# Output projection: the identity matrix kept in SBUF from the attention phase, and the residual load split in two and reordered among the attention and weight loads

A Trainium2 kernel in raw Bass, reviewed for correctness before it was run.

## The reference

~~~python
import numpy as np
import jax
import jax.numpy as jnp
def _softmax(x, axis=-1):
    return jax.nn.softmax(x, axis=axis)
def _gelu(x):
    return jax.nn.gelu(x, approximate=True)
def _silu(x):
    return jax.nn.silu(x)
def _sigmoid(x):
    return jax.nn.sigmoid(x)
def _layernorm(x, axis=-1, eps=1e-05):
    m = jnp.mean(x, axis=axis, keepdims=True)
    v = jnp.var(x, axis=axis, keepdims=True)
    return (x - m) / jnp.sqrt(v + eps)
def _scatter_add(tgt, idx, src, axis=0):
    return tgt.at[idx].add(src)
def _segment_sum(src, seg, n):
    return jax.ops.segment_sum(src, seg, n)
kernel_name = 'mk_seq_preln_d1_jaxref_r4_17151c'
def setup_inputs(seed: int=0):
    np.random.seed(seed)
    _w = jnp.asarray
    def _L0_attn_setup():
        import jax, jax.numpy as jnp
        import numpy as np
        DIM_MODEL = 512
        DQK = 64
        DV = 64
        NUM_HEADS = 32
        NUM_GROUPS = 8
        H_PER_G = NUM_HEADS // NUM_GROUPS
        ROPE_THETA = 10000.0
        RMS_EPS = 1e-06
        def _rope(x):
            d = x.shape[-1]
            s = x.shape[-2]
            inv_freq = 1.0 / ROPE_THETA ** (jnp.arange(0, d, 2, dtype=jnp.float32) / d)
            ang = jnp.arange(s, dtype=jnp.float32)[:, None] * inv_freq[None, :]
            cos, sin = (jnp.cos(ang), jnp.sin(ang))
            x1, x2 = (x[..., :d // 2], x[..., d // 2:])
            return jnp.concatenate([x1 * cos - x2 * sin, x2 * cos + x1 * sin], axis=-1)
        key = jax.random.key(seed)
        k1, k2, k3 = jax.random.split(key, 3)
        b, s = (2, 512)
        concat = NUM_HEADS * DQK + NUM_GROUPS * (DQK + DV)
        x = jax.random.normal(k1, (b, s, DIM_MODEL), dtype=jnp.float32)
        w_in = jax.random.normal(k2, (concat, DIM_MODEL), dtype=jnp.float32) * DIM_MODEL ** (-0.5)
        w_out = jax.random.normal(k3, (DIM_MODEL, NUM_HEADS * DV), dtype=jnp.float32) * (NUM_HEADS * DV) ** (-0.5)
        rms_w = jnp.ones((DIM_MODEL,), dtype=jnp.float32)
        return {'x': x, 'w_in': w_in, 'w_out': w_out, 'rms_w': rms_w}
    _L0_attn_in = _L0_attn_setup()
    def _L0_ffn_setup():
        import jax, jax.numpy as jnp
        import numpy as np
        D_MODEL = 512
        D_EXPERT = 2048
        EPS = 1e-08
        def ternary_quant(w):
            scale = jnp.mean(jnp.abs(w)) + EPS
            q = jnp.clip(jnp.round(w / scale), -1.0, 1.0) * scale
            return w + jax.lax.stop_gradient(q - w)
        key = jax.random.key(seed)
        k_x, k_up, k_gate, k_down = jax.random.split(key, 4)
        std_in = 1.0 / np.sqrt(D_MODEL)
        std_exp = 1.0 / np.sqrt(D_EXPERT)
        return {'x': jax.random.normal(k_x, (4, 512, D_MODEL), dtype=jnp.float32), 'W_up': jax.random.normal(k_up, (D_EXPERT, D_MODEL), dtype=jnp.float32) * std_in, 'W_gate': jax.random.normal(k_gate, (D_EXPERT, D_MODEL), dtype=jnp.float32) * std_in, 'W_down': jax.random.normal(k_down, (D_MODEL, D_EXPERT), dtype=jnp.float32) * std_exp}
    _L0_ffn_in = _L0_ffn_setup()
    _d = {'L0_attn_x': _L0_attn_in['x'], 'L0_attn_w_in': _L0_attn_in['w_in'], 'L0_attn_w_out': _L0_attn_in['w_out'], 'L0_attn_rms_w': _L0_attn_in['rms_w'], 'L0_ffn_W_up': _L0_ffn_in['W_up'], 'L0_ffn_W_gate': _L0_ffn_in['W_gate'], 'L0_ffn_W_down': _L0_ffn_in['W_down']}
    _x0 = _d['L0_attn_x']
    _d['L0_attn_x'] = jax.random.normal(jax.random.fold_in(jax.random.key(seed), 1), (1, 2048, 512), dtype=_x0.dtype)
    del _x0
    return _d
def reference(L0_attn_x, L0_attn_w_in, L0_attn_w_out, L0_attn_rms_w, L0_ffn_W_up, L0_ffn_W_gate, L0_ffn_W_down):
    def _L0_attn_ref(x, w_in, w_out, rms_w):
        import jax, jax.numpy as jnp
        import numpy as np
        DIM_MODEL = 512
        DQK = 64
        DV = 64
        NUM_HEADS = 32
        NUM_GROUPS = 8
        H_PER_G = NUM_HEADS // NUM_GROUPS
        ROPE_THETA = 10000.0
        RMS_EPS = 1e-06
        def _rope(x):
            d = x.shape[-1]
            s = x.shape[-2]
            inv_freq = 1.0 / ROPE_THETA ** (jnp.arange(0, d, 2, dtype=jnp.float32) / d)
            ang = jnp.arange(s, dtype=jnp.float32)[:, None] * inv_freq[None, :]
            cos, sin = (jnp.cos(ang), jnp.sin(ang))
            x1, x2 = (x[..., :d // 2], x[..., d // 2:])
            return jnp.concatenate([x1 * cos - x2 * sin, x2 * cos + x1 * sin], axis=-1)
        b, s, _ = x.shape
        y = x * jax.lax.rsqrt(jnp.mean(x * x, axis=-1, keepdims=True) + RMS_EPS) * rms_w
        y = jnp.einsum('bsm,cm->bsc', y, w_in)
        cq = NUM_HEADS * DQK
        ck = NUM_GROUPS * DQK
        q, k, v = (y[..., :cq], y[..., cq:cq + ck], y[..., cq + ck:])
        q = q.reshape(b, s, NUM_GROUPS, H_PER_G, DQK).transpose(0, 2, 3, 1, 4)
        k = k.reshape(b, s, NUM_GROUPS, DQK).transpose(0, 2, 1, 3)[:, :, None]
        v = v.reshape(b, s, NUM_GROUPS, DV).transpose(0, 2, 1, 3)[:, :, None]
        q = _rope(q)
        k = _rope(k)
        qk = jnp.einsum('bghsd,bgxpd->bghsp', q, k) * DQK ** (-0.5)
        causal = jnp.tril(jnp.ones((s, s), dtype=bool))
        qk = jnp.where(causal, qk, -jnp.inf)
        attn = jax.nn.softmax(qk, axis=-1)
        o = jnp.einsum('bghsp,bgxpd->bghsd', attn, v)
        o = o.transpose(0, 3, 1, 2, 4).reshape(b, s, NUM_HEADS * DV)
        y = jnp.einsum('bsc,mc->bsm', o, w_out)
        return x + y
    def _L0_ffn_ref(x, W_up, W_gate, W_down):
        import jax, jax.numpy as jnp
        import numpy as np
        D_MODEL = 512
        D_EXPERT = 2048
        EPS = 1e-08
        def ternary_quant(w):
            scale = jnp.mean(jnp.abs(w)) + EPS
            q = jnp.clip(jnp.round(w / scale), -1.0, 1.0) * scale
            return w + jax.lax.stop_gradient(q - w)
        wu = ternary_quant(W_up)
        wg = ternary_quant(W_gate)
        wd = ternary_quant(W_down)
        up = jnp.einsum('bsd,ed->bse', x, wu)
        gate = jnp.einsum('bsd,ed->bse', x, wg)
        hidden = jax.nn.silu(up) * gate
        return jnp.einsum('bse,de->bsd', hidden, wd)
    x = L0_attn_x
    x = x + _L0_attn_ref(_layernorm(x, axis=-1), L0_attn_w_in, L0_attn_w_out, L0_attn_rms_w)
    x = x + _L0_ffn_ref(_layernorm(x, axis=-1), L0_ffn_W_up, L0_ffn_W_gate, L0_ffn_W_down)
    return x
_drawn_inputs = setup_inputs
def setup_inputs(seed=0):
    import zlib
    import numpy as np
    out = dict(_drawn_inputs(seed))
    spreads = {'L0_attn_rms_w': (1.0, 0.6)}
    factors = {}
    for name, (base, spread) in spreads.items():
        noise = np.random.default_rng([zlib.crc32(name.encode()), seed]).standard_normal(out[name].shape)
        drawn = base * np.exp(spread * noise) if base else spread * noise
        out[name] = jnp.asarray(drawn.astype(out[name].dtype))
    for name, factor in factors.items():
        out[name] = (out[name] * factor).astype(out[name].dtype)
    return out
~~~

## The kernel before

This version passed the check below.

Parts that the change does not touch are left out, as marked.

~~~python
import math
from contextlib import ExitStack
import numpy as np
import concourse.bass as bass
from concourse import mybir
F32 = mybir.dt.float32
F16 = mybir.dt.float16
ALU = mybir.AluOpType
ACT = mybir.ActivationFunctionType
AX = mybir.AxisListType
P = 128
S = 2048
D = 512
KT = D // P
TT = S // P
DH = 64
GROUPS = 8
HG = 4
GC = HG * DH + 2 * DH
C = HG * GROUPS * DH
CT = C // P
CHUNK = 512
TPC = CHUNK // P
NCH = S // CHUNK
E = 2048
ET = E // P
NW = D * E // P
NQ = 4
QC = C // NQ
QN = NW // NQ
LN_EPS = 1e-5
RMS_EPS = 1e-6
Q_EPS = 1e-8
W_SCALE = 256.0
M_SCALE = 16.0
SCALE = DH ** -0.5
VW = DH + 1 + DH + 1
VU = 2 * DH + 1
def normalise(nc, x, rms_w, resid_dram, yh, yl, ident, ahead):
    x_v = x[0].rearrange("(n p) d -> p n d", p=P)
    r_v = resid_dram.rearrange("(n p) d -> p n d", p=P)
    with ExitStack() as ctx:
        sb = lambda name, shape, dt: ctx.enter_context(nc.sbuf_tensor(name, shape, dt))
        sem = lambda name: ctx.enter_context(nc.semaphore(name))
        rmsw = sb("rmsw", [P, D], F32)
        xin = sb("xin", [P, TT, D], F32)
        stats = sb("n_stats", [P, 2, TPC, 6], F32)
        mv = sb("n_mv", [P, 2, TPC, 2], F32)
# ... lines 49 to 57 left out
        pt = ctx.enter_context(nc.psum_tensor("n_pt", [P, TPC, KT, P], F32))
        ident_in = sem("n_ident_in")
        rmsw_in = sem("n_rmsw_in")
        x_in = [sem(f"n_x_in{i}") for i in range(NCH)]
# ... lines 62 to 80 left out
        def _(sp):
            for c in range(NCH):
                sp.dma_start(xin[:, tiles(c), :], x_v[:, tiles(c), :]).then_inc(x_in[c], 16)
                if c == 0:
                    sp.dma_start(ident[:, :], ahead[0][1]).then_inc(ident_in, 16)
                    sp.dma_start(rmsw[:, :], rms_w.rearrange("(a d) -> a d", a=1).to_broadcast([P, D]))\
                        .then_inc(rmsw_in, 16)
            for to, source in ahead[1:]:
                sp.dma_start(to, source).then_inc(ahead_in, 16)
            for b in range(NCH):
                sp.wait_ge(z_ready, TPC * (b + 1))
                sp.dma_start(r_v[:, tiles(b), :], xin[:, tiles(b), :]).then_inc(z_out, 16)
            sp.wait_ge(z_out, 16 * NCH)
            sp.wait_ge(ahead_in, 16 * (len(ahead) - 1))
# ... lines 95 to 172 left out
        def _(pe):
            pe.wait_ge(ident_in, 16)
            for n in range(TT):
                pe.wait_ge(y_ready, n + 1)
                if n >= TPC:
                    pe.wait_ge(lo_ready, n - TPC + 1)
                for k in range(KT):
                    last = nc.tensor.transpose(pt[:, n % TPC, k, :], y[:, n % TPC, k * P:(k + 1) * P], ident[:, :])
                last.then_inc(yt_ready, 1)
UNITS = NCH * HG
KEY_TILES = [TPC * (u // HG + 1) for u in range(UNITS)]
FIRST_STEP = [sum(KEY_TILES[:u]) for u in range(UNITS + 1)]
STEPS = FIRST_STEP[UNITS]
PIECES = STEPS
PV_LAG = 5
RING = 8
RING32 = 5
SBANKS = 3
OUT_LAG = PV_LAG - 2
TURN_LAG = 1
V_LAG = 3
ROPE_LAG = 5
TILES_KEPT = 4
HEAD = 3
MROW_SLOT = (2, 4, 4, 4)
TURN_PARTS = (0, 1, 2, HG, 3)
POOL_STEPS = [i for i in range(STEPS) if (i % 2 if i < FIRST_STEP[13] else i % 5 in (1, 3))]
DVE_STEPS = [i for i in range(STEPS) if i not in POOL_STEPS]
DVE_HEAD, POOL_HEAD = (sum(i < HEAD for i in steps) for steps in (DVE_STEPS, POOL_STEPS))
# ... lines 202 to 210 left out
EXP_AHEAD = -min(bank_before(i) for i in range(SBANKS + 1))
# ... lines 212 to 249 left out
OPENING = opening()
SLOTS = slots()
JOBS = [job for _, job, _ in SLOTS if job]
# ... lines 253 to 255 left out
OPENING_SIDE = side_work(OPENING)
SLOTS_SIDE = side_work(SLOTS)
# ... lines 258 to 261 left out
OPENING_JOBS = [job for _, job, _ in OPENING if job]
W_SPLIT = {FIRST_STEP[9] + 3 * kt: kt for kt in range(KT)}
TURNS = NCH * (HG + 1)
def slot(part, n):
    return part[n] if 0 <= n < len(part) else (None, None, [])
def attention(nc, w_in_t, w_out_t, attn_dram, yh, yl, ident, consts, cos, sin, wraw, raw):
    w_v = w_in_t.rearrange("g (k p) n -> p g k n", p=P)
    out_v = attn_dram.rearrange("(c t p) (g d) -> p c t g d", p=P, c=NCH, g=GROUPS)
    with ExitStack() as ctx:
        sb = lambda name, shape, dt: ctx.enter_context(nc.sbuf_tensor(name, shape, dt))
        sem = lambda name: ctx.enter_context(nc.semaphore(name))
# ... lines 273 to 280 left out
        k_h1 = sb("k_h1", [P, 2, S], F16)
        v = sb("v", [P, 2, TT, VW], F16)
        q_hh = sb("q_hh", [P, 2, HG, CHUNK], F16)
        q_lm = sb("q_lm", [P, 2, HG, CHUNK], F16)
# ... lines 285 to 295 left out
        ps = ctx.enter_context(nc.psum_tensor("a_ps", [P, 8, 512], F32))
# ... lines 297 to 336 left out
        def _(sp):
            load_w = lambda g: sp.dma_start(wraw[:, :, :], w_v[:, bass.ds(g, 1), :, :].rearrange("p a k n -> p (a k) n"))\
                .then_inc(w_loaded, 16)
            sp.dma_start(raw.rearrange("p (k n) -> p k n", n=D), w_out_t.rearrange("(k p) n -> p k n", p=P))\
                .then_inc(w_out_in, 16)
            with sp.Fori(0, GROUPS) as g:
                sp.wait_ge(w_low, (g + 1) * KT)
                load_w(g + 1)
# ... lines 345 to 353 left out
        def _(pe):
            pe.wait_ge(ones_set, 3)
            def group(g, par, part):
                def side_read(kind, ahead, *arg):
                    if kind == "piece":
                        pe.wait_ge(maxs_used, (g + ahead) * PIECES + FIRST_STEP[arg[0]] + arg[1] + 1)
                    elif kind == "proj":
                        pe.wait_ge(proj_out, (g + ahead) * TT + arg[0] + 1)
                    elif kind == "turn":
                        pe.wait_ge(turn_low, (g + ahead) * TURNS + turn_count(*arg))
# ... lines 364 to 385 left out
                def turn(ahead, c, e):
                    pe.wait_ge(roped_ready, (g + ahead) * TT + TPC * (c + 1) + TILES_KEPT)
                    bank = take_bank("turn", ahead, c, e)
                    for t in range(TPC):
                        last = nc.tensor.transpose(bank[:, t * P:(t + 1) * P],
                                                   roped[:, t, e].rearrange("p a d -> p (a d)"), ident[:, :])
                    last.then_inc(misc_ready, 1)
                def max_rows(ahead, u):
# ... lines 394 to 466 left out
            group(0, 0, OPENING)
            with pe.Fori(0, GROUPS // 2) as pair:
                for par in range(2):
                    group(pair * 2 + par, par, SLOTS)
        @block.scalar
        def _(act):
            act.wait_ge(ones_set, 3)
            def group(g, par, part):
                jobs_before = 0 if part is OPENING else len(OPENING_JOBS) + g * len(JOBS)
                def weights_high(ahead, kt):
                    if kt == 0:
                        act.wait_ge(w_loaded, (g + ahead + 1) * 16)
                    nc.scalar.activation(wh[:, kt, :], wraw[:, kt, :], ACT.Copy, scale=W_SCALE).then_inc(w_high, 1)
                def exps(i, ahead=0):
                    gg = g + ahead
# ... lines 482 to 488 left out
                    s = sbank(i)[:, r * P:CHUNK]
                    nc.scalar.activation(p32[:, i % RING32, r * P:CHUNK], s, ACT.Exp, scale=SCALE)
                    nc.scalar.activation(ph[:, i % RING, r * P:CHUNK], s, ACT.Exp, scale=SCALE).then_inc(exp_done, 1)
                def job_out(k, kind, ahead, *arg):
                    act.wait_ge(misc_ready, jobs_before + k + 1)
                    side = par ^ ahead
                    bank = side_bank(part, (kind, ahead, *arg))
                    if kind == "proj":
                        t, = arg
                        act.wait_ge(roped_ready, (g + ahead) * TT + t + 1)
                        nc.scalar.activation(proj[:, t % TILES_KEPT, :], bank[:, 0:GC], ACT.Copy,
                                             scale=1.0 / W_SCALE).then_inc(proj_out, 1)
                    elif kind == "turn":
                        c, e = arg
# ... lines 503 to 537 left out
            group(0, 0, OPENING)
            with act.Fori(0, GROUPS // 2) as pair:
                for par in range(2):
                    group(pair * 2 + par, par, SLOTS)
        @block.vector
        def _(dve):
# ... lines 544 to 549 left out
            def group(g, par, part):
# ... lines 551 to 580 left out
                def split_v(ahead, t):
                    gg, side = g + ahead, par ^ ahead
                    vp = proj[:, t % TILES_KEPT, (HG + 1) * DH:GC]
                    dve.wait_ge(proj_out, gg * TT + t + 1)
                    nc.vector.tensor_copy(v[:, side, t, 0:DH], vp).then_inc(v_high, 1)
                    dve.wait_ge(v_high, gg * TT + t + 1)
                    nc.vector.tensor_tensor(v[:, side, t, DH + 1:VU], vp, v[:, side, t, 0:DH], ALU.subtract)
                def turn_low_part(ahead, c, e):
# ... lines 589 to 597 left out
                def rope_sum(ahead, t):
                    dve.wait_ge(rope_parts, (g + ahead) * TT + t + 1)
                    twice = lambda a: a[:, t % TILES_KEPT].unsqueeze(2).broadcast_to([P, HG + 1, 2, DH])
                    nc.vector.tensor_tensor(roped[:, t % TPC], twice(rope_a), twice(rope_b), ALU.add)\
# ... lines 602 to 631 left out
            group(0, 0, OPENING)
            with dve.Fori(0, GROUPS // 2) as pair:
                for par in range(2):
                    group(pair * 2 + par, par, SLOTS)
        @block.gpsimd
        def _(pool):
# ... lines 638 to 642 left out
            def group(g, par, part):
# ... lines 644 to 650 left out
                def rope(ahead, t):
                    b, half = t % TILES_KEPT, DH // 2
                    heads = proj[:, b, 0:(HG + 1) * DH].rearrange("p (h d) -> p h d", d=DH)
                    spread = lambda a, w: a.unsqueeze(1).broadcast_to([P, HG + 1, w])
                    pool.wait_ge(proj_out, (g + ahead) * TT + t + 1)
                    pool.wait_ge(roped_ready, (g + ahead) * TT + t + 1)
                    nc.gpsimd.tensor_tensor(rope_a[:, b], heads, spread(cos[:, t, :], DH), ALU.mult)
                    nc.gpsimd.tensor_tensor(rope_b[:, b, :, 0:half], heads[:, :, half:DH],
# ... lines 659 to 670 left out
                    nc.gpsimd.tensor_tensor(onorm[:, c % 2, :, h, :], osum[:, u % 2],
                                            rden[:, u % 2, :].unsqueeze(2).broadcast_to([P, TPC, DH]),
                                            ALU.mult).then_inc(o_norm, 1)
                for n in range(len(part) + 1):
                    if (job := slot(part, n - 1)[1]) and job[0] == "proj":
                        rope(*job[1:])
                    step = slot(part, n - 1)[0]
                    if step is not None:
                        if step in POOL_STEPS[POOL_HEAD:]:
                            low_part(step)
                        if step - OUT_LAG in FIRST_STEP[1:]:
                            unit_normalise(FIRST_STEP.index(step - OUT_LAG) - 1)
                for i in POOL_STEPS[:POOL_HEAD]:
                    low_part(i, ahead=int(part is SLOTS))
                if part is SLOTS:
                    unit_normalise(UNITS - 1)
            group(0, 0, OPENING)
            with pool.Fori(0, GROUPS // 2) as pair:
                for par in range(2):
                    group(pair * 2 + par, par, SLOTS)
def output_projection(nc, raw, ffn_t, ident_dram, attn_dram, resid_dram, tern, scale, x2, xh, xl):
    a_v = attn_dram.rearrange("(n p) (q c) -> p n q c", p=P, q=NQ)
    r_v = resid_dram.rearrange("(n p) d -> p n d", p=P)
    f_v = ffn_t.rearrange("m p n -> p m n")
    with ExitStack() as ctx:
        sb = lambda name, shape, dt: ctx.enter_context(nc.sbuf_tensor(name, shape, dt))
        sem = lambda name: ctx.enter_context(nc.semaphore(name))
        ident = sb("p_ident", [P, P], F32)
        ones = sb("p_ones", [P, P], F32)
        mhalf = sb("p_mhalf", [P, 1], F32)
        wh = sb("p_wh", [P, CT, D], F16)
        wl = sb("p_wl", [P, CT, D], F16)
        att = sb("p_att", [P, NQ, QC], F32)
        ath = sb("p_ath", [P, 2, CT, P], F16)
        atl = sb("p_atl", [P, 2, CT, P], F16)
        stats = sb("p_stats", [P, 6], F32)
        mv = sb("p_mv", [P, 2], F32)
        veps = sb("p_veps", [P, 1], F32)
        rstd = sb("p_rstd", [P, 1], F32)
        ln = sb("p_ln", [P, D], F32)
        sums = sb("p_abs_sums", [P, 3, NQ], F32)
        total = sb("p_abs_total", [P, 3], F32)
        half = sb("p_half", [P, 3, 2], F32)
        below = sb("p_below", [P, 2, QN // 2], F16)
        credit = sb("p_credit", [P, 3], F32)
        ps = ctx.enter_context(nc.psum_tensor("p_ps", [P, 8, 512], F32))
        tbank = lambda q: ps[:, q, :]
        ybank = lambda i: ps[:, 4 + i % 2, :]
        lbank = ps[:, 6, :]
        abank = ps[:, 7, :]
        by_tile = lambda bank: bank.rearrange("p (k n) -> p k n", k=4)
        raw_q = lambda q: raw[:, q * QN:(q + 1) * QN]
        halves = lambda r: slice(r * QN // 2, (r + 1) * QN // 2)
        raw_h = lambda r: raw[:, halves(r)]
        tern_h = lambda c, r: tern[:, bass.ds(c, 1), halves(r)].rearrange("p a n -> p (a n)")
        ident_in = sem("p_ident_in")
        ones_set = sem("p_ones_set")
        half_set = sem("p_half_set")
        raw_in = [sem(f"p_raw_in{q}") for q in range(NQ)]
        raw_used = sem("p_raw_used")
        w_high = sem("p_w_high")
        z_in = sem("p_z_in")
        att_in = [sem(f"p_att_in{q}") for q in range(NQ)]
        turned = sem("p_turned")
        t_high = sem("p_t_high")
        t_low = sem("p_t_low")
        y_ready = sem("p_y_ready")
        x2_ready = sem("p_x2_ready")
        stat = sem("p_stat")
        aggr = sem("p_aggr")
        var_ready = sem("p_var_ready")
        rstd_ready = sem("p_rstd_ready")
        ln_ready = sem("p_ln_ready")
        ln_turned = sem("p_ln_turned")
        ln_high = sem("p_ln_high")
        ln_low = sem("p_ln_low")
        summed = sem("p_abs_summed")
        totalled = sem("p_abs_totalled")
        spread = sem("p_abs_spread")
        scaled = sem("p_scale_ready")
        tern_ready = sem("p_tern_ready")
        block = ctx.enter_context(nc.Block())
        COMPARED = [[[], [0], [1, 2], [3]], [[4], [5], [6], [7]]]
        def chunks(eng, steps):
            with eng.Fori(0, NCH - 2) as c:
                steps(c, True, True, True)
            steps(NCH - 2, True, False, True)
            steps(NCH - 1, False, False, False)
        @block.sync
        def _(sp):
            def load_att(n, q, wait=True):
                if wait:
                    sp.wait_ge(turned, NQ * (n - 1) + q + 1)
                sp.dma_start(att[:, q, :], a_v[:, bass.ds(n, 1), q, :].rearrange("p a c -> p (a c)"))\
                    .then_inc(att_in[q], 16)
            def load_raw(m, q):
                sp.wait_ge(raw_used, 2 * NQ * m + 2 * q + 2)
                sp.dma_start(raw_q(q), f_v[:, bass.ds(m, 1), q * QN:(q + 1) * QN].rearrange("p a n -> p (a n)"))\
                    .then_inc(raw_in[q], 16)
            sp.dma_start(ident[:, :], ident_dram).then_inc(ident_in, 16)
            for q in range(NQ):
                load_att(0, q, wait=False)
            sp.dma_start(x2[:, :, :], r_v).then_inc(z_in, 16)
            for q in range(NQ):
                load_att(1, q)
            for q in range(NQ):
                load_raw(0, q)
            for q in range(NQ):
                load_att(2, q)
            def steps(c, quantise, load_next, full):
                for t in range(TPC):
                    if full or t < TPC - 3:
                        for q in range(NQ):
                            load_att(c * TPC + t + 3, q)
                    if load_next and t >= 2:
                        load_raw(c + 1, 2 * (t - 2))
                        load_raw(c + 1, 2 * (t - 2) + 1)
            chunks(sp, steps)
        @block.tensor
        def _(pe):
            def turn(n, q, free=True):
                pe.wait_ge(att_in[q], 16 * n + 16)
                if free:
                    pe.wait_ge(t_low, NQ * (n - 1) + q + 1)
                for k in range(4):
                    last = nc.tensor.transpose(tbank(q)[:, k * P:(k + 1) * P], att[:, q, k * P:(k + 1) * P], ident[:, :])
                last.then_inc(turned, 1)
            def project(n, b, q):
                pe.wait_ge(t_low, NQ * n + q + 1)
                for k in range(4 * q, 4 * q + 4):
                    for j, (a, w) in enumerate([(ath, wh), (ath, wl), (atl, wh)]):
                        last = nc.tensor.matmul(ybank(b), a[:, b, k, :], w[:, k, :], start=(k == 0 and j == 0),
                                                stop=(k == CT - 1 and j == 2))
                if q == NQ - 1:
                    last.then_inc(y_ready, 1)
            pe.wait_ge(ident_in, 16)
            pe.wait_ge(ones_set, 1)
            for q in range(NQ):
                turn(0, q, free=False)
            for q in range(NQ):
                pe.wait_ge(raw_used, 2 * q + 2)
                project(0, 0, q)
                turn(1, q)
            def steps(c, quantise, load_next, full):
                for t in range(TPC):
                    i = c * TPC + t
                    for q in range(NQ):
                        if full or t < TPC - 1:
                            project(i + 1, (t + 1) % 2, q)
                        if full or t < TPC - 2:
                            turn(i + 2, q)
                        if q == 1:
                            if quantise and t == 2:
                                pe.wait_ge(totalled, c + 1)
                                nc.tensor.matmul(abank[:, 0:1], ones[:, :], total[:, bass.ds(c, 1)], start=True,
                                                 stop=True).then_inc(spread, 1)
                            pe.wait_ge(ln_ready, i + 1)
                            pe.wait_ge(ln_low, i + 1)
                            for k in range(KT):
                                last = nc.tensor.transpose(lbank[:, k * P:(k + 1) * P], ln[:, k * P:(k + 1) * P],
                                                           ident[:, :])
                            last.then_inc(ln_turned, 1)
            chunks(pe, steps)
        @block.scalar
        def _(act):
# ... lines 836 to 838 left out
            for q in range(NQ):
                nc.scalar.activation(wh[:, 4 * q:4 * q + 4, :], by_tile(raw_q(q)), ACT.Copy,
                                     scale=W_SCALE).then_inc(w_high, 1)
                high(0, 0, q)
            for q in range(NQ):
                high(1, 1, q)
            def steps(c, quantise, load_next, full):
                for t in range(TPC):
                    i = c * TPC + t
                    for q in range(NQ):
                        if full or t < TPC - 2:
                            act.wait_ge(y_ready, i + 1)
                            high(i + 2, t % 2, q)
                        if q == 1:
                            act.wait_ge(ln_turned, i + 1)
                            nc.scalar.activation(xh[:, :, bass.ds(i * P, P)], by_tile(lbank), ACT.Copy).then_inc(ln_high, 1)
                    if quantise and t < 2:
                        for q in (2 * t, 2 * t + 1):
                            act.wait_ge(raw_in[q], 16 * c + 16)
                            nc.scalar.activation(tern[:, bass.ds(c, 1), q * QN:(q + 1) * QN]
                                                 .rearrange("p a n -> p (a n)"), raw_q(q), ACT.Abs,
                                                 accum_out=sums[:, bass.ds(c, 1), q:q + 1]
                                                 .rearrange("p a n -> p (a n)")).then_inc(summed, 1)
            chunks(act, steps)
        @block.vector
        def _(dve):
            nc.vector.memset(mhalf[:, :], -0.5).then_inc(half_set, 1)
            nc.vector.memset(ones[:, :], 1.0).then_inc(ones_set, 1)
            nc.vector.memset(credit[:, 0:1], 0.0).then_inc(ln_low, 1)
            nc.vector.memset(credit[:, 2:3], 0.0).then_inc(tern_ready, 2)
            def low(n, b, q):
                dve.wait_ge(t_high, NQ * n + q + 1)
                out = (slice(None), b, slice(4 * q, 4 * q + 4), slice(None))
                nc.vector.tensor_tensor(atl[out], by_tile(tbank(q)), ath[out], ALU.subtract).then_inc(t_low, 1)
            for q in range(NQ):
                dve.wait_ge(w_high, q + 1)
                nc.vector.scalar_tensor_tensor(wl[:, 4 * q:4 * q + 4, :], by_tile(raw_q(q)), W_SCALE,
                                               wh[:, 4 * q:4 * q + 4, :], ALU.mult, ALU.subtract).then_inc(raw_used, 2)
                low(0, 0, q)
            for q in range(NQ):
                low(1, 1, q)
            dve.wait_ge(z_in, 16)
            def layer_norm(i, b):
                tile = x2[:, bass.ds(i, 1), :].rearrange("p a d -> p (a d)")
                dve.wait_ge(y_ready, i + 1)
                nc.vector.scalar_tensor_tensor(tile, ybank(b), 1.0 / W_SCALE, tile, ALU.mult, ALU.add)\
                    .then_inc(x2_ready, 1)
                dve.wait_ge(x2_ready, i + 1)
                nc.vector.memset(credit[:, 1:2], 0.0)
                nc.vector.bn_stats(stats[:, :], tile).then_inc(stat, 1)
                dve.wait_ge(stat, i + 1)
                nc.vector.memset(credit[:, 1:2], 0.0)
                nc.vector.bn_aggr(mv[:, :], stats[:, :]).then_inc(aggr, 1)
                dve.wait_ge(aggr, i + 1)
                nc.vector.tensor_scalar(veps[:, :], mv[:, 1:2], LN_EPS, None, ALU.add).then_inc(var_ready, 1)
                dve.wait_ge(rstd_ready, i + 1)
                nc.vector.tensor_scalar(ln[:, :], tile, mv[:, 0:1], rstd[:, :], ALU.subtract,
                                        ALU.mult).then_inc(ln_ready, 1)
            def tern_scale(c):
                m = bass.ds(c, 1)
                dve.wait_ge(spread, c + 1)
                nc.vector.tensor_scalar(scale[:, m], abank[:, 0:1], 1.0 / (D * E), Q_EPS,
                                        ALU.mult, ALU.add).then_inc(scaled, 1)
                dve.wait_ge(scaled, 3 * c + 1)
                for side, sign in enumerate((0.5, -0.5)):
                    nc.vector.tensor_scalar(half[:, m, side:side + 1].rearrange("p a n -> p (a n)"), scale[:, m],
                                            sign, None, ALU.mult).then_inc(scaled, 1)
                dve.wait_ge(scaled, 3 * c + 3)
            def compare(c, r):
# ... lines 908 to 912 left out
                compared.then_inc(raw_used, 1)
            def steps(c, quantise, load_next, full):
                m = bass.ds(c, 1)
                for t in range(TPC):
                    i = c * TPC + t
                    layer_norm(i, t % 2)
                    for q in range(NQ):
                        if full or t < TPC - 2:
                            low(i + 2, t % 2, q)
                        if q == 1:
                            dve.wait_ge(ln_high, i + 1)
                            cols = bass.ds(i * P, P)
                            nc.vector.tensor_tensor(xl[:, :, cols], by_tile(lbank), xh[:, :, cols],
                                                    ALU.subtract).then_inc(ln_low, 1)
                        if quantise and t == 2 and q == 0:
                            dve.wait_ge(summed, NQ * c + NQ)
                            nc.vector.reduce_sum(total[:, m], sums[:, m, :].rearrange("p a n -> p (a n)"), AX.X)\
                                .then_inc(totalled, 1)
                        if quantise and t == 2 and q == 1:
                            tern_scale(c)
                        if quantise and t >= 2:
                            for r in COMPARED[t - 2][q]:
                                compare(c, r)
            chunks(dve, steps)
        @block.gpsimd
        def _(pool):
            pool.wait_ge(half_set, 1)
            def steps(c, quantise, load_next, full):
                m = bass.ds(c, 1)
                for t in range(TPC):
                    pool.wait_ge(var_ready, c * TPC + t + 1)
                    nc.gpsimd.tensor_tensor(rstd[:, :], veps[:, :], mhalf[:, :], ALU.pow).then_inc(rstd_ready, 1)
                    if quantise and t >= 2:
                        for r in range(NQ * (t - 2), NQ * (t - 1)):
                            pool.wait_ge(raw_used, 2 * NQ * (c + 1) + r + 1)
                            nc.gpsimd.tensor_tensor(tern_h(c, r), tern_h(c, r), below[:, r % 2, :], ALU.subtract)                                .then_inc(tern_ready, 1)
            chunks(pool, steps)
def feed_forward(nc, tern, scale, x2, xh, xl, out):
    up = tern[:, 0, :].rearrange("p (k n) -> p k n", k=KT)
    gate = tern[:, 1, :].rearrange("p (k n) -> p k n", k=KT)
    down = tern[:, 2, :].rearrange("p (k n) -> p k n", k=ET)
    o_v = out[0].rearrange("(n p) d -> p n d", p=P)
    with ExitStack() as ctx:
        sb = lambda name, shape, dt: ctx.enter_context(nc.sbuf_tensor(name, shape, dt))
        sem = lambda name: ctx.enter_context(nc.semaphore(name))
# ... lines 958 to 963 left out
        ps = ctx.enter_context(nc.psum_tensor("f_ps", [P, 8, 512], F32))
# ... lines 965 to 979 left out
        def _(sp):
            with sp.Fori(0, TT) as i:
                sp.wait_ge(res_ready, i + 3)
                sp.dma_start(o_v[:, bass.ds(i, 1), :], x2[:, bass.ds(i, 1), :]).then_inc(res_out, 16)
            sp.wait_ge(res_out, 16 * TT)
        @block.tensor
        def _(pe):
            def product(bank, w, c, e):
                for k in range(KT):
                    for x in (xh, xl):
                        last = nc.tensor.matmul(bank, w[:, k, e * P:(e + 1) * P], x[:, k, bass.ds(c * CHUNK, CHUNK)],
                                                start=(k == 0 and x is xh), stop=(k == KT - 1 and x is xl))
                return last
            def up_and_gate(c, e):
# ... lines 994 to 996 left out
                product(gbank(e), gate, c, e).then_inc(gate_ready, 1)
            def chunk(c, full):
                for e in range(1, ET):
                    up_and_gate(c, e)
                if full:
                    up_and_gate(c + 1, 0)
                pe.wait_ge(h_low, c * ET + ET + 2)
# ... lines 1004 to 1010 left out
            up_and_gate(0, 0)
            with pe.Fori(0, NCH - 1) as c:
                chunk(c, True)
            chunk(NCH - 1, False)
        @block.scalar
        def _(act):
            with act.Fori(0, NCH) as c:
                for e in range(ET):
                    n = c * ET + e
                    act.wait_ge(up_ready, n + 1)
                    act.wait_ge(hid_ready, n + 1)
                    nc.scalar.activation(silu[:, e % 2, :], ubank(e), ACT.Silu, scale=scale[:, 0:1])\
                        .then_inc(silu_ready, 1)
        @block.vector
        def _(dve):
            for n, s in enumerate((silu_ready, hid_ready, h_low, res_ready)):
                nc.vector.memset(credit[:, n:n + 1], 0.0).then_inc(s, 2)
            nc.vector.tensor_tensor(sgd[:, :], scale[:, 1:2], scale[:, 2:3], ALU.mult).then_inc(sgd_ready, 1)
            def hidden(c, e):
                n = c * ET + e
# ... lines 1031 to 1037 left out
            def result(c, t):
                i = c * TPC + t
                tile = x2[:, bass.ds(i, 1), :].rearrange("p a d -> p (a d)")
                dve.wait_ge(down_ready, i + 1)
                nc.vector.scalar_tensor_tensor(tile, dbank(t), sgd[:, :], tile, ALU.mult, ALU.add)\
                    .then_inc(res_ready, 1)
            def chunk(c, full):
                for e in range(1, ET):
                    hidden(c, e)
                    high(c, e - 1)
                high(c, ET - 1)
                if full:
                    hidden(c + 1, 0)
                for t in range(TPC):
                    result(c, t)
            dve.wait_ge(sgd_ready, 1)
            hidden(0, 0)
            with dve.Fori(0, NCH - 1) as c:
                chunk(c, True)
            chunk(NCH - 1, False)
        @block.gpsimd
        def _(pool):
            with pool.Fori(0, NCH) as c:
                for e in range(ET):
                    pool.wait_ge(h_high, c * ET + e + 1)
                    nc.gpsimd.tensor_tensor(hl[:, e, :], hid[:, e % 2, :], hh[:, e, :], ALU.subtract).then_inc(h_low, 1)
def build(nc, x, w_in_t, w_out_t, rms_w, ffn_t, cos_dram, sin_dram, ident_dram, half_consts, out):
    resid = nc.dram_tensor("resid_scratch", (S, D), F32, kind="Internal").ap()
    attn = nc.dram_tensor("attn_scratch", (S, C), F32, kind="Internal").ap()
    with nc.sbuf_tensor("raw", [P, NW], F32) as raw:
        with ExitStack() as ctx:
            sb = lambda name, shape, dt: ctx.enter_context(nc.sbuf_tensor(name, shape, dt))
            yh = sb("yh", [P, KT, S], F16)
            yl = sb("yl", [P, KT, S], F16)
            ident = sb("ident_sb", [P, P], F32)
            consts = sb("consts", [P, 4, P], F16)
            cos = sb("cos_sb", [P, TT, DH], F32)
            sin = sb("sin_sb", [P, TT, DH], F32)
            wraw = sb("wraw", [P, KT, GC], F32)
            ahead = [(ident[:, :], ident_dram),
                     (wraw[:, :, :], w_in_t[0].rearrange("(k p) n -> p k n", p=P)),
                     (consts[:, :, :], half_consts),
                     (cos[:, :, :], cos_dram.rearrange("(n p) d -> p n d", p=P)),
                     (sin[:, :, :], sin_dram.rearrange("(n p) d -> p n d", p=P))]
            normalise(nc, x, rms_w, resid, yh, yl, ident, ahead)
            attention(nc, w_in_t, w_out_t, attn, yh, yl, ident, consts, cos, sin, wraw, raw[:, :])
        with ExitStack() as ctx:
            sb = lambda name, shape, dt: ctx.enter_context(nc.sbuf_tensor(name, shape, dt))
            tern = sb("tern", [P, 3, NW], F16)
            scale = sb("tern_scale", [P, 3], F32)
            x2 = sb("x2", [P, TT, D], F32)
            xh = sb("xh", [P, KT, S], F16)
            xl = sb("xl", [P, KT, S], F16)
            output_projection(nc, raw, ffn_t, ident_dram, attn, resid, tern, scale, x2, xh, xl)
            feed_forward(nc, tern, scale, x2, xh, xl, out)
def shape_constants():
    inv_freq = (np.float32(1.0) / np.float32(10000.0) ** (np.arange(0, DH, 2, dtype=np.float32) / np.float32(DH)))
    ang = np.arange(S, dtype=np.float32)[:, None] * inv_freq.astype(np.float32)[None, :]
    cos, sin = np.cos(ang).astype(np.float32), np.sin(ang).astype(np.float32)
    big = np.float16(30000.0)
    key, query = np.arange(P)[:, None], np.arange(P)[None, :]
    half = np.stack([np.eye(P), np.eye(P) * big, np.where(key > query, -big, 0), np.where(query > key, -big, 0)], axis=1)
    return (np.concatenate([cos, cos], 1), np.concatenate([-sin, sin], 1), np.eye(P, dtype=np.float32),
            half.astype(np.float16))
def kernel(L0_attn_x, L0_attn_w_in, L0_attn_w_out, L0_attn_rms_w, L0_ffn_W_up, L0_ffn_W_gate, L0_ffn_W_down):
    import concourse.bacc as bacc
    from concourse.bass_utils import run_bass_kernel_spmd
    w = np.asarray(L0_attn_w_in)
    nq, nk = C, GROUPS * DH
    by_group = np.concatenate([w[:nq].reshape(GROUPS, HG * DH, D), w[nq:nq + nk].reshape(GROUPS, DH, D),
                               w[nq + nk:].reshape(GROUPS, DH, D)], axis=1)
    by_group = np.concatenate([by_group, by_group[:1]])
    ffn_t = np.stack([np.asarray(m).T.reshape(-1, P, m.shape[0]).transpose(1, 0, 2).reshape(P, -1)
                      for m in (L0_ffn_W_up, L0_ffn_W_gate, L0_ffn_W_down)])
    cos, sin, ident, half = shape_constants()
    arrays = {
        "x": np.asarray(L0_attn_x), "w_in_t": by_group.transpose(0, 2, 1), "w_out_t": np.asarray(L0_attn_w_out).T,
        "rms_w": np.asarray(L0_attn_rms_w), "ffn_t": ffn_t, "cos": cos, "sin": sin, "ident": ident, "half_consts": half,
    }
    arrays = {n: np.ascontiguousarray(a) for n, a in arrays.items()}
    nc = bacc.Bacc("TRN2", target_bir_lowering=False, num_devices=1)
    args = [nc.dram_tensor(n, a.shape, mybir.dt.from_np(a.dtype), kind="ExternalInput").ap() for n, a in arrays.items()]
    out = nc.dram_tensor("out", (1, S, D), F32, kind="ExternalOutput").ap()
# ... lines 1121 to 1123 left out
~~~

## The change

The output projection should start its first transposes sooner. It now uses the identity matrix already in SBUF from the earlier phases, so nothing is reloaded from DRAM. The 4 MiB residual load is cut into the first four token tiles, which the first chunk needs, and the remaining twelve, which are queued behind the next attention tiles and the first FFN weights. The vector engine waits for the second part only once the first chunk is finished.

~~~diff
--- before.py
+++ after.py
@@ -687,16 +687,15 @@
             group(0, 0, OPENING)
             with pool.Fori(0, GROUPS // 2) as pair:
                 for par in range(2):
                     group(pair * 2 + par, par, SLOTS)
-def output_projection(nc, raw, ffn_t, ident_dram, attn_dram, resid_dram, tern, scale, x2, xh, xl):
+def output_projection(nc, raw, ffn_t, ident, attn_dram, resid_dram, tern, scale, x2, xh, xl):
     a_v = attn_dram.rearrange("(n p) (q c) -> p n q c", p=P, q=NQ)
     r_v = resid_dram.rearrange("(n p) d -> p n d", p=P)
     f_v = ffn_t.rearrange("m p n -> p m n")
     with ExitStack() as ctx:
         sb = lambda name, shape, dt: ctx.enter_context(nc.sbuf_tensor(name, shape, dt))
         sem = lambda name: ctx.enter_context(nc.semaphore(name))
-        ident = sb("p_ident", [P, P], F32)
         ones = sb("p_ones", [P, P], F32)
         mhalf = sb("p_mhalf", [P, 1], F32)
         wh = sb("p_wh", [P, CT, D], F16)
         wl = sb("p_wl", [P, CT, D], F16)
@@ -722,15 +721,14 @@
         raw_q = lambda q: raw[:, q * QN:(q + 1) * QN]
         halves = lambda r: slice(r * QN // 2, (r + 1) * QN // 2)
         raw_h = lambda r: raw[:, halves(r)]
         tern_h = lambda c, r: tern[:, bass.ds(c, 1), halves(r)].rearrange("p a n -> p (a n)")
-        ident_in = sem("p_ident_in")
         ones_set = sem("p_ones_set")
         half_set = sem("p_half_set")
         raw_in = [sem(f"p_raw_in{q}") for q in range(NQ)]
         raw_used = sem("p_raw_used")
         w_high = sem("p_w_high")
-        z_in = sem("p_z_in")
+        z_in = [sem(f"p_z_in{i}") for i in range(2)]
         att_in = [sem(f"p_att_in{q}") for q in range(NQ)]
         turned = sem("p_turned")
         t_high = sem("p_t_high")
         t_low = sem("p_t_low")
@@ -766,18 +764,18 @@
             def load_raw(m, q):
                 sp.wait_ge(raw_used, 2 * NQ * m + 2 * q + 2)
                 sp.dma_start(raw_q(q), f_v[:, bass.ds(m, 1), q * QN:(q + 1) * QN].rearrange("p a n -> p (a n)"))\
                     .then_inc(raw_in[q], 16)
-            sp.dma_start(ident[:, :], ident_dram).then_inc(ident_in, 16)
             for q in range(NQ):
                 load_att(0, q, wait=False)
-            sp.dma_start(x2[:, :, :], r_v).then_inc(z_in, 16)
             for q in range(NQ):
                 load_att(1, q)
+            sp.dma_start(x2[:, 0:TPC, :], r_v[:, 0:TPC, :]).then_inc(z_in[0], 16)
+            for q in range(NQ):
+                load_att(2, q)
             for q in range(NQ):
                 load_raw(0, q)
-            for q in range(NQ):
-                load_att(2, q)
+            sp.dma_start(x2[:, TPC:TT, :], r_v[:, TPC:TT, :]).then_inc(z_in[1], 16)
             def steps(c, quantise, load_next, full):
                 for t in range(TPC):
                     if full or t < TPC - 3:
                         for q in range(NQ):
@@ -802,9 +800,8 @@
                         last = nc.tensor.matmul(ybank(b), a[:, b, k, :], w[:, k, :], start=(k == 0 and j == 0),
                                                 stop=(k == CT - 1 and j == 2))
                 if q == NQ - 1:
                     last.then_inc(y_ready, 1)
-            pe.wait_ge(ident_in, 16)
             pe.wait_ge(ones_set, 1)
             for q in range(NQ):
                 turn(0, q, free=False)
             for q in range(NQ):
@@ -876,9 +873,9 @@
                                                wh[:, 4 * q:4 * q + 4, :], ALU.mult, ALU.subtract).then_inc(raw_used, 2)
                 low(0, 0, q)
             for q in range(NQ):
                 low(1, 1, q)
-            dve.wait_ge(z_in, 16)
+            dve.wait_ge(z_in[0], 16)
             def layer_norm(i, b):
                 tile = x2[:, bass.ds(i, 1), :].rearrange("p a d -> p (a d)")
                 dve.wait_ge(y_ready, i + 1)
                 nc.vector.scalar_tensor_tensor(tile, ybank(b), 1.0 / W_SCALE, tile, ALU.mult, ALU.add)\
@@ -932,8 +929,10 @@
                             tern_scale(c)
                         if quantise and t >= 2:
                             for r in COMPARED[t - 2][q]:
                                 compare(c, r)
+                if full:
+                    dve.wait_ge(z_in[1], 16)
             chunks(dve, steps)
         @block.gpsimd
         def _(pool):
             pool.wait_ge(half_set, 1)
@@ -1063,14 +1062,13 @@
                     nc.gpsimd.tensor_tensor(hl[:, e, :], hid[:, e % 2, :], hh[:, e, :], ALU.subtract).then_inc(h_low, 1)
 def build(nc, x, w_in_t, w_out_t, rms_w, ffn_t, cos_dram, sin_dram, ident_dram, half_consts, out):
     resid = nc.dram_tensor("resid_scratch", (S, D), F32, kind="Internal").ap()
     attn = nc.dram_tensor("attn_scratch", (S, C), F32, kind="Internal").ap()
-    with nc.sbuf_tensor("raw", [P, NW], F32) as raw:
+    with nc.sbuf_tensor("raw", [P, NW], F32) as raw, nc.sbuf_tensor("ident_sb", [P, P], F32) as ident:
         with ExitStack() as ctx:
             sb = lambda name, shape, dt: ctx.enter_context(nc.sbuf_tensor(name, shape, dt))
             yh = sb("yh", [P, KT, S], F16)
             yl = sb("yl", [P, KT, S], F16)
-            ident = sb("ident_sb", [P, P], F32)
             consts = sb("consts", [P, 4, P], F16)
             cos = sb("cos_sb", [P, TT, DH], F32)
             sin = sb("sin_sb", [P, TT, DH], F32)
             wraw = sb("wraw", [P, KT, GC], F32)
@@ -1087,9 +1085,9 @@
             scale = sb("tern_scale", [P, 3], F32)
             x2 = sb("x2", [P, TT, D], F32)
             xh = sb("xh", [P, KT, S], F16)
             xl = sb("xl", [P, KT, S], F16)
-            output_projection(nc, raw, ffn_t, ident_dram, attn, resid, tern, scale, x2, xh, xl)
+            output_projection(nc, raw, ffn_t, ident, attn, resid, tern, scale, x2, xh, xl)
             feed_forward(nc, tern, scale, x2, xh, xl, out)
 def shape_constants():
     inv_freq = (np.float32(1.0) / np.float32(10000.0) ** (np.arange(0, DH, 2, dtype=np.float32) / np.float32(DH)))
     ang = np.arange(S, dtype=np.float32)[:, None] * inv_freq.astype(np.float32)[None, :]
~~~

## The check

The check is the build for the chip, then a run in the instruction-level simulator with its race detector on. The run must end, and the outputs must be finite and agree with the reference within bounds. The ways it can end:

A. it passes
B. a data race: two accesses to the same memory (SBUF, PSUM or DRAM) that nothing orders, a PSUM bank conflict among them
C. a semaphore race: a wait that different increments can meet, or an increment or clear that is not ordered with a wait and can change what the wait sees
D. deadlock or hang: instructions wait on each other for ever, whether the build finds the cycle, the simulator stops, or the run times out
E. NaN or inf turns up in an output or on the way
F. wrong values: finite, but they differ from the reference by more than the check allows
G. a read of memory that was never written or still holds another tile's data, or an access out of bounds
H. the build refuses the kernel: no space, an operand or instruction that the hardware rules do not allow, or a check of the builder such as low-precision accumulation
I. the chip stops the program with an error

## The review, before the run

**Identity matrix.** `ident_sb` moves to the outer `with`, beside `raw`, so its bytes stay allocated through all four phases.
- Its only visible writer is the DMA in `normalise` (`ahead[0][1]`, `ident_in`). PE waits `pe.wait_ge(ident_in, 16)` there before its first transpose. The later PE reads in `output_projection` follow that wait in PE's own stream, so the removed wait loses no ordering.
- The attention code shown only reads `ident`, as a transpose operand. `tern`, `x2` and the `p_*` tensors are allocated while `ident` is held, so none can overlay it.
- `ident_dram` is still used in `ahead`, and the call passes the handle in the right position.

**Space.** In the projection phase 512 bytes of `p_ident` go and 512 bytes of `ident_sb` come.
- The phase holds 147456 bytes of `raw`, `tern`, `x2`, `xh` and `xl`. The two 512-byte squares, `wh`/`wl` (32768), `att`/`ath`/`atl` (24576), `ln` (2048), `below` (4096) and about 150 bytes of small tensors bring it to about 212120.
- The Trainium skill's SBUF page gives about 208 KiB usable, or 212992. This is tight but the same as before.
- `normalise` and `attention` keep their totals. Only `feed_forward` grows, by 512 bytes. It has dropped the projection's locals; its `hh` and `hl` are about 16 KiB each if sized by use, so there is room.

**x2 against its two DMAs.** The only x2 accesses shown in this phase are the two loads and DVE's `layer_norm(i, …)` on tile i.
- Tiles 0–3 are covered by `dve.wait_ge(z_in[0], 16)` before `chunks`.
- Tiles 4–15 are covered by `if full: dve.wait_ge(z_in[1], 16)` at the end of `steps`. `chunks` passes `full` as True for c=0, 1 and 2 and False for c=3. The wait after c=0 therefore stands before tile 4, and later executions are already met.
- While the second DMA is in flight DVE touches only tiles 0–3, which are disjoint bytes.
- In `feed_forward`, x2 is read after DVE has passed both waits.

**Semaphore counts.** Each `z_in` gets exactly one DMA of 16 and is waited at 16. Separate semaphores matter, since the skill's DMA page warns that two transfers in flight on one semaphore can fill each other's count. `att_in[q]` still rises by 16 per tile, and each next load waits on `turned`, which follows PE's wait for the previous one. The total number of semaphores is unchanged.

**Deadlock in the new SP order: att(0), att(1), x2 head, att(2), raw(0), x2 tail.**
- att(1,q) needs `turned >= q+1`, that is `turn(0,q)`, which of the loads needs only att(0).
- att(2,q) needs `turned >= 5+q`, that is `turn(1,q)`. That follows `raw_used >= 2q+2`, `project(0,0,q)` and att(1). `raw_used` there comes from splitting the output weights that attention loaded, so neither raw(0) nor x2 is needed.
- raw(0,q) needs `raw_used >= 2q+2`, at most 8, all reached in the DVE prologue.
- The x2 tail has no wait of its own and is issued before SP enters `chunks`.
- DVE's first `layer_norm` needs the x2 head, queued before att(2). PE's wait for `ln_ready` at t=0, q=1 is therefore met.
- DVE's wait after c=0 rests only on loads already issued.

**Reused buffers.** `att[:, q, :]` is overwritten only after `turned` for the previous tile. `raw_q(q)` is overwritten only after `raw_used`, which follows both the ACT read (`w_high`) and the DVE read. Swapping att(2) and raw(0) removes neither wait.

**Shapes and numerics.** `x2[:, 0:TPC, :]` with `r_v[:, 0:TPC, :]` and the `TPC:TT` pair match and cover all 16 tiles. No arithmetic changes. `resid_scratch` was finished by the `z_out` wait in `normalise`.

**Least trusted place.** The `z_in[1]` wait sits at the end of `steps` under `full`. It would fail if the first chunk were not full or if tile 4 were touched in c=0. DVE's lookahead, `low(i + 2, …)`, touches `ath`, `atl` and PSUM, not x2, so this closes.

Chances: A 93%, B 2%, C 1%, D 1%, E 0.5%, F 0.5%, G 0.5%, H 1%, I 0.5%.

Forecast: A

## The result

The version passed the check.

## Which parts matter

Each of these was run through the same check:

- the change without its part at lines 698 to 726 (from `ident = sb("p_ident", [P, P], F32)`) of the kernel before: read memory that it had not written, or went out of bounds ("RuntimeError: Attempt to read data for sbuf tensor p_ident (id: 54) accessed memory that's potentially conflicting with /   - q_lm (line 271, ")

## Why

**Identity matrix.** The change moves `ident_sb` to the outer `with`, next to `raw`, so its bytes stay allocated until `feed_forward` ends. Its one visible write is the first entry of `ahead`, loaded on `ident_in` in `normalise`. PE runs `pe.wait_ge(ident_in, 16)` there, before its first transpose. PE's transposes in `output_projection` come later in PE's own order, so they need no second load and no second wait.

The identity parts of this change depend on each other. The local `ident = sb("p_ident", [P, P], F32)` and its DMA with PE's wait must go together; its semaphore then has no use. The run without the part at lines 698 to 726 kept the local declaration while the load and the wait were gone. The local name then hid the new parameter `ident`, and PE's transposes used a fresh tensor that nothing had written. The tool reported a read of `p_ident` "potentially conflicting with" `q_lm`, an attention tensor. So the identity must come in as the argument, with no local tensor of that name. That part of the explanation is decided by a run.

**x2 in two loads.** DVE reads and rewrites tile i of `x2` in `layer_norm(i, t % 2)`.
- Tiles 0 to 3 belong to c = 0 and are covered by `dve.wait_ge(z_in[0], 16)` before `chunks`.
- Tile 4 is first touched in c = 1. The line `if full:` / `dve.wait_ge(z_in[1], 16)` stands at the end of `steps`, so DVE passes it at the end of c = 0. It is emitted in the loop body (c = 0 and 1) and again for c = 2, and the later executions are already satisfied.
- The second load writes `x2[:, TPC:TT, :]`, which c = 0 does not touch.

A `z_in[1]` wait placed only after the loop would let c = 1 read tiles 4 to 7 with no earlier wait on that load's own semaphore. One semaphore shared by both loads, with a wait for 16, would be unsafe. The Trainium skill's DMA page says that with two transfers in flight on one semaphore, the later one's early completions can fill the count before the earlier one has fully landed. Both slips: not run.

**SP's new order.** SP issues in order, so each wait delays everything behind it.
- `load_att(1, q)` waits for `turned` at q + 1, which `turn(0, q)` supplies from the first attention loads.
- The first part of `x2` follows and has no wait.
- `load_att(2, q)` waits for `turned` at 5 + q, from `turn(1, q)`. That needs the first two attention tiles, `raw_used` at 2q + 2, and `project(0, 0, q)`, all reached before DVE's `z_in[0]` wait.
- `load_raw(0, q)` waits for `raw_used` at 2q + 2, at most 8. DVE's opening loop adds 2 for each of four quarters, which makes 8.
- The second part of `x2` then goes out before SP enters `chunks`.

SP's opening therefore never waits for work that lies behind DVE's `z_in` waits. If the first part of `x2` were queued behind an attention load that needs a `turn` in `steps`, a cycle could form, because from `turn(2, 2)` on those turns stand behind PE's wait for `ln_ready`, which DVE raises only in `layer_norm`. Not run.

**Not settled.** The one run with a part left out tests only the identity declaration (and its then unused semaphore). The split load, its waits and the new order are confirmed only by the whole version passing. No time was shown, so neither is any gain.

## On a chip

The pass shows that the waits order the accesses in the simulator; it does not show whether the new order shortens the start on a chip. By the skill's DMA page, all these loads share the same 16 DMA engines, and completion is not FIFO per issuing engine. Correctness rests on the full-count waits in the code, and the speed on nothing shown.

## The review in hindsight

The forecast was right. Two steps decided it. For the identity: "PE waits `pe.wait_ge(ident_in, 16)` there before its first transpose", joined to the observation that the bytes stay allocated through every phase. For the split load: "The wait after c=0 therefore stands before tile 4", reached by counting which calls of `steps` get `full` as True.

The SP order was closed by numbers: `turned` at 5 + q, and `raw_used` at most 8 in the DVE prologue. The review also checked that the part of `x2` still in flight is disjoint from the tiles DVE uses.

One point was passed over quickly. The review treats the removal of `p_ident` as a matter of space: "512 bytes of `p_ident` go and 512 bytes of `ident_sb` come". The run with that part left out shows that it also decides which tensor PE reads, because a local `ident` would hide the argument and never be loaded. This did not affect the forecast, since the change does remove the declaration.

## What to carry to other kernels

When a constant is kept on chip across phases in place of a reload, check that its allocation spans every reader, that an earlier wait, in the reader's own stream or one that the reader is ordered behind, covers the write, and that no local tensor of the same name remains. The run that kept the local declaration without its load read a tensor that nothing had written. When one load is split, give each piece its own semaphore, as the skill's DMA page advises for transfers in flight, and find the first loop trip that touches the later piece.
